# A change to a kernel

A Trainium2 kernel in raw Bass for eight cores. Each change is traced through the code before it is run; then its result is given, and at the end why.

## The inputs

The reference program's inputs, by name, type and shape, before any split over the cores:

~~~text
L0_attn_x: float32 [2, 4096, 2048]
L0_attn_w_dq: float32 [2048, 128]
L0_attn_gamma_q: float32 [128]
L0_attn_w_uq: float32 [128, 2048]
L0_attn_w_dkv: float32 [2048, 192]
L0_attn_gamma_kv: float32 [128]
L0_attn_w_ukv: float32 [128, 1280]
L0_attn_w_o: float32 [4096, 2048]
L0_ffn_w_up: float32 [4096, 2048]
L0_ffn_w_down: float32 [2048, 4096]
~~~

## The kernel

This version passes the check below. Parts that the changes do not touch are left out, as marked.

~~~python
import contextlib
import numpy as np
import ml_dtypes
import concourse.bass as bass
import concourse.mybir as mybir
from concourse.bass_utils import run_bass_kernel_spmd
F32 = mybir.dt.float32
BF16 = mybir.dt.bfloat16
FP16 = mybir.dt.float16
I32 = mybir.dt.int32
I16 = mybir.dt.int16
AF = mybir.ActivationFunctionType
# ... lines 13 to 15 left out
B, S, D = 2, 4096, 2048
# ... lines 17 to 34 left out
    def up(self, sem, *name, by=1):
        self.n[sem] = self.n.get(sem, 0) + by
        if name:
            self.at[(sem,) + name] = self.n[sem]
# ... lines 39 to 62 left out
PAIRS = attention_pairs()
LAST_OF = {p.n: k for k, p in enumerate(PAIRS) if p.last}
UNIT_AT = {28 + 4 * u: u for u in range(64)}
SUM_AT = {}
for _k in range(48):
    _at = 20 + 16 * _k // 3
    while _at in SUM_AT or PAIRS[_at].diag:
        _at += 1
    SUM_AT[_at] = _k
STREAM = [("x", k) for k in range(32)]
for k in range(16):
    STREAM += [("wo", 2 * k), ("ws", 3 * k), ("wo", 2 * k + 1), ("ws", 3 * k + 1), ("ws", 3 * k + 2)]
N5 = len(STREAM)
for k in range(48, 64):
    STREAM.append(("ws", k))
    if k in (51, 54, 57, 60):
        STREAM.append(("wf", (k - 51) // 3))
STREAM += [("wf", k) for k in range(4, NPC)]
SLOT, LAND, PRIOR = {}, {}, {}
_uses, _user = [0] * 6, [None] * 6
for _p, _it in enumerate(STREAM):
    _s = _p % 5 if _p < N5 else (_p - N5) % 3
    SLOT[_it], PRIOR[_it] = _s, _user[_s]
    _uses[_s] += 1
    _user[_s] = _it
    LAND[_it] = 16 * _uses[_s]
# ... lines 89 to 95 stand in the diff
RING_END = {s: [it for it in STREAM[:N5] if SLOT[it] == s][-1] for s in (3, 4)}
def build_program():
    first = Counts()
    _write(first)
    second = Counts(first.at)
    return _write(second)
def _write(c):
    nc = bass.Bass("TRN2", target_bir_lowering=False,
                   detect_race_conditions=False)
    def din(name, shape, dtype=F32):
        return nc.dram_tensor(name, list(shape), dtype,
                              kind="ExternalInput").ap()
    x_pc = din("x_pc", (32, P, D))
    x_own = din("x_own", (OWN * P, D))
    wdq_t = din("wdq_t", (P, 16 * CQ))
    wdkv_t = din("wdkv_t", (P, 16 * (CKV + KR)))
    wuq_p = din("wuq_p", (CQ, 2048))
    wuv_t = din("wuv_t", (P, 8 * CKV))
    wo_pc = din("wo_pc", (32, P, D))
    w_pc = din("w_pc", (NPC, P, D))
    consts_f = din("consts_f", (P, NCF))
    consts_b = din("consts_b", (P, NCB), BF16)
    ropeK = din("ropeK", (NCH, P, 256))
    out_own = nc.dram_tensor("out_own", [OWN * P, D], F32,
                             kind="ExternalOutput").ap()
    x1_dram = nc.dram_tensor("x1_dram", [OWN * P, D], F32,
# ... lines 122 to 125 left out
    with top:
# ... lines 127 to 227 left out
        ps = top.enter_context(nc.psum_tensor("ps", [P, 4096], F32))
# ... lines 229 to 248 left out
        pe4_, dve4_, act4_, pool4_ = sem("ffn_pe"), sem("ffn_dve"), sem("ffn_act"), sem("ffn_pool")
        NCONST = 2 * 16
        FEW, EARLY = 5, 8
        BOUNDS = ((0, FEW), (FEW, OWN))
        BOUND_BANK = (1, 6)
        NORM_BANK = {("q", r): 6 if r == 7 else 4 for r in range(NCH)}
        assert LAST_OF[3] == EARLY - 1 and all(PAIRS[k].width <= 512 for k in range(1, EARLY, 2))
        def slot_bank(n):
            return 2 if n < 4 else 4 + n % 2
        def norm_bank(n):
            return 6 if n < 4 else 7
        SUMS_AT, SPREAD_AT = {}, {}
        for n_ in range(32):
            k_ = LAST_OF[n_] + 2 if n_ >= 4 else EARLY + 3 * n_
            SUMS_AT.setdefault(k_, []).append(n_)
            SPREAD_AT.setdefault(k_ + 2, []).append(n_)
        def order(oc):
            if oc == 3:
                for p_ in range(3):
                    yield from ((2 * p_, 0), (2 * p_ + 1, 0), (2 * p_, 1), (2 * p_ + 1, 1))
                yield from ((6, 0), (6, 1), (7, 0), (7, 1))
            else:
                for half in range(2):
                    for q in range(OWN):
                        yield q, half
        UP_BANK = ((4, 5, 0, 1), (2, 3, 6, 7))
# ... lines 275 to 288 stand in the diff
            if n in SIGNED:
                e.wait_ge(act4_, c("act", "wq", n))
            else:
                e.wait_ge(pool4_, c("pool", "wq", n))
        def consumed(e, item):
            kind, k = item
            if kind == "x":
                e.wait_ge(pool1, c("pool1", "x", k))
            elif kind == "wo":
                e.wait_ge(pool2, c("pool2", "wo", k))
            elif kind == "ws" and k < 48:
                e.wait_ge(dve2, c("dve2", "ws", k))
            elif kind == "ws":
                e.wait_ge(act3, c("act3", "ws", k))
            else:
                rounded(e, k)
        def landed(e, item):
            e.wait_ge(ring_landed[SLOT[item]], LAND[item])
        with nc.Block() as blk:
            @blk.sync
            def _(s):
                sources = {"x": x_pc, "wo": wo_pc, "ws": w_pc, "wf": w_pc}
                def piece(item):
                    if PRIOR[item]:
                        consumed(s, PRIOR[item])
                    s.dma_start(out=ring[SLOT[item]][:], in_=sources[item[0]][item[1]]
# ... lines 315 to 343 left out
                for t in range(OWN - 1):
                    s.wait_ge(dve4_, c("dve", "out", t))
                    s.dma_start(out=out_own[t * P:(t + 1) * P, :], in_=y2[t][:]).then_inc(out_stored, 16)
                for k in range(2):
                    s.wait_ge(dve4_, c("dve", "out7", k))
# ... lines 349 to 352 left out
            def _(p):
                for n in range(32):
# ... lines 355 to 357 left out
                    src = ring[SLOT[("x", n)]]
                    p.tensor_copy(ap3(xo[n % 4], 0, [[512, P], [P, 4], [32, 4], [1, 32]]),
                                  ap3(src, 0, [[D, P], [512, 4], [P, 4], [1, 32]])).then_inc(pool1, 1)
                    c.up("pool1")
                    p.tensor_copy(xT[n % 6][:], src[:]).then_inc(pool1, 1)
# ... lines 363 to 399 left out
                        p.wait_ge(pe1, c("pe1", "qn", NCH - 1))
                    p.tensor_copy(wob[n % 4][:], ring[SLOT[("wo", n)]][:]).then_inc(pool2, 1)
                    c.up("pool2", "wo", n)
                def clip(n):
                    if n >= 40:
                        p.wait_ge(pe4_, c("pe", "w", n - 8))
                    elif n in (34, 35):
                        p.wait_ge(pe4_, c("pe", "p", FAST[-1], 3))
                    elif n in (32, 33):
                        p.wait_ge(pe4_, c("pe", "w", n - 6))
                        p.wait_ge(pool4_, c("pool", "s", 3, n - 6))
                    elif n >= 36:
                        p.wait_ge(pe4_, c("pe", "w", n - 8))
                    elif n >= 6:
                        p.wait_ge(pe4_, c("pe", "w", n - 6))
                    elif n == 4:
                        p.wait_ge(dve3, c("dve3", "xq", 7))
                        p.wait_ge(spilled[7], 16)
                    p.wait_ge(dve4_, c("dve", "wint", n))
                    p.tensor_scalar((wqh if n < 32 else wq)[wslot(n)][:], ringi[SLOT[("wf", n)]][:], 1.0, -1.0,
                                    op0=ALU.min, op1=ALU.max).then_inc(pool4_, 1)
                    c.up("pool", "wq", n)
                def own():
                    p.wait_ge(pool4_, c.now("pool"))
                def wsums(g):
# ... lines 425 to 431 stand in the diff
                    for k, (out, one, other, op) in enumerate(((s1, a21, a22, ALU.add), (a21, a11, a21, ALU.subtract),
                                                               (s2, a22, a21, ALU.subtract), (s4, a12, s2, ALU.subtract))):
                        for i, n in enumerate(both):
                            if k == 0:
                                rounded(p, n)
                            else:
                                p.wait_ge(pool4_, c("pool", "s", k - 1, n))
                            p.tensor_tensor(out[i], one[i], other[i], op=op).then_inc(pool4_, 1)
                            c.up("pool", "s", k, n)
                def xsums(t):
                    p.wait_ge(dve3, c("dve3", "xT", t + 4))
                    p.wait_ge(act3, c("act3", "xT", t + 4))
                    if t == 0:
                        for i in range(4):
                            p.wait_ge(spilled[i], 16)
                    b11, b21, b12, b22 = (ap3(xqA, (t + 4 * half) * D + odd * P, [[OWN * D, P], [2 * P, 8], [1, P]])
                                          for half in range(2) for odd in range(2))
                    t1, t2, t3, t4 = (ap3(xs[i], t * P, [[4096, P], [512, 8], [1, P]]) for i in range(4))
                    p.tensor_tensor(t1, b12, b11, op=ALU.subtract).then_inc(pool4_, 1)
                    c.up("pool")
                    own()
                    p.tensor_tensor(t2, b22, t1, op=ALU.subtract).then_inc(pool4_, 1)
                    c.up("pool")
                    p.tensor_tensor(t3, b22, b12, op=ALU.subtract).then_inc(pool4_, 1)
                    c.up("pool")
                    own()
                    p.tensor_tensor(t4, b21, t2, op=ALU.subtract).then_inc(pool4_, 1)
                    c.up("pool", "xs", t)
                for n in range(4):
                    clip(n)
                p.wait_ge(spilled[4], 16)
                p.wait_ge(dve3, c("dve3", "xq", 4))
                p.dma_start(out=y1[7][:], in_=x_own[7 * P:8 * P, :]).then_inc(xres_landed[7], 16)
                xsums(0)
                xsums(1)
                clip(4)
# ... lines 468 to 477 stand in the diff
            @blk.tensor
            def _(e):
                def main(r, k):
                    at0 = (r % 2) * 1024
                    if r == 0 and k == 0:
                        e.wait_ge(dve1, c("dve1", "wdkv"))
                        e.wait_ge(act1, c("act1", "wdq"))
                    if r >= 2 and k == 0:
                        e.wait_ge(dve1, c("dve1", "cqT", r - 2))
                    n = 4 * r + k
                    e.wait_ge(pool1, c("pool1", "x", n))
                    for q_ in range(4):
                        dc = 4 * k + q_
                        for j in range(4):
                            if j == 2:
                                e.matmul(ps[:, at0 + 384:at0 + 512],
                                         xo[n % 4][:, q_ * P:(q_ + 1) * P],
                                         wdqb[:, dc * P:(dc + 1) * P], start=False, stop=dc == 15)
                            o_ = at0 + (j // 2) * 512 + (j % 2) * 192
                            i = e.matmul(ps[:, o_:o_ + 192], xT[n % 6][:, q_ * 512 + j * P:q_ * 512 + (j + 1) * P],
                                         wdkvb[:, dc * 192:(dc + 1) * 192], start=dc == 0 and j % 2 == 0,
                                         stop=dc == 15 and j == 3)
                    i.then_inc(pe1, 1)
                    c.up("pe1", "x", n)
                def turn(r):
# ... lines 503 to 611 left out
                def values(k):
# ... lines 613 to 625 left out
                    for a, (kt, j, o_, w) in enumerate(p_.tiles):
                        dst = ap3(ps, ob + 32 * j, [[4096, P], [P, 4], [1, P - 32 * j]]) if j else ps[:, ob:ob + 512]
                        i = e.matmul(dst, zt[:, kt * P:(kt + 1) * P], E[k % 3][:, o_:o_ + w],
# ... lines 629 to 752 left out
                def up(kb, half):
                    ic, b, g = kb // 4, kb % 4, kb // 2
                    bnk = UP_BANK[half][b]
                    if ic:
                        e.wait_ge(dve4_, c("dve", "h", *LAST_USER[kb, half]))
                    else:
                        e.wait_ge(dve3, c("dve3", "xT", 4 * half + 3))
                        e.wait_ge(act3, c("act3", "xT", 4 * half + 3))
                        if bnk < 4:
                            e.wait_ge(dve3, c("dve3", "y", 7, bnk))
                        elif bnk == 7:
                            e.wait_ge(dve4_, c("dve", "sd"))
                    last = b % 2 == 1 and half == 1
                    for k in range(16):
                        n = 2 * g + k // 8
                        if k % 8 == 0:
                            rounded(e, n)
                        at0 = (b % 2 * 2 + k % 2) * 512 + k % 8 // 2 * P
                        i = e.matmul(bank(bnk), wqh[n % 6][:, at0:at0 + P],
                                     ap3(xqA, half * 4 * D + k * P, [[OWN * D, P], [D, 4], [1, P]]),
                                     start=k == 0, stop=k == 15)
                        if last and k % 8 == 7:
                            i.then_inc(pe4_, 1)
                            c.up("pe", "w", n)
                        if k == 8 and (kb, half) == (28, 1):
                            turn_largest(0)
                        elif k == 8 and (kb, half) == (29, 1):
                            spread_scale(0)
                    if not last:
                        i.then_inc(pe4_, 1)
                        c.up("pe")
                    c.at[("pe", "up", kb, half)] = c.now("pe")
                def product(g, m):
# ... lines 786 to 792 stand in the diff
                        e.wait_ge(dve4_, c("dve", "h", 2 * g - 2, 1) if g - 1 in FAST else c("dve", "h", 2, 0))
                    elif m == 3:
                        e.wait_ge(dve4_, c("dve", "sum", g, 22))
                    else:
                        e.wait_ge(act4_, c("act", "part", g, {6: 1, 7: 6, 4: 7}[m]))
                    if m == 6 and g == FAST[0]:
                        e.wait_ge(pool4_, c("pool", "xs", 3))
                    for k in range(8):
                        n, k2 = 2 * g + k // 4, k % 4
                        if k2 == 0:
                            if m <= 2:
                                rounded(e, n)
                            elif m == 6:
                                e.wait_ge(pool4_, c("pool", "s", 2, n))
                            elif m == 3:
                                e.wait_ge(pool4_, c("pool", "s", 3, n))
                        at0 = weights[1] * 512 + k2 * P
                        w_ = (wqh[n % 6] if weights[0] == "q" else wsm[n % 4])[:, at0:at0 + P]
                        if rows[0] == "t":
                            x_ = xs[rows[1]][:, k * 512:(k + 1) * 512]
                        else:
                            x_ = ap3(xqA, rows[1] * 4 * D + (2 * k + rows[2]) * P, [[OWN * D, P], [D, 4], [1, P]])
                        i = e.matmul(bank(bnk), w_, x_, start=m in (1, 2, 5) and k == 0,
                                     stop=k == 7, skip_group_check=True)
                    i.then_inc(pe4_, 1)
# ... lines 818 to 820 left out
                def turn_largest(half):
                    e.wait_ge(dve4_, c("dve", "hmx", half))
                    e.wait_ge(dve4_, c("dve", "h", 29, half))
# ... lines 824 to 826 left out
                    i.then_inc(pe4_, 1)
                    c.up("pe", "turn", half)
                def spread_scale(half):
                    e.wait_ge(dve4_, c("dve", "hscale", half))
                    e.wait_ge(dve4_, c("dve", "h", 28 + 2 * half, half))
# ... lines 832 to 834 left out
                    i.then_inc(pe4_, 1)
                    c.up("pe", "scale", half)
                def down_first(half):
                    for k in range(32):
# ... lines 839 to 841 left out
                        if k % 2 == 0:
                            e.wait_ge(act4_, c("act", "conv", half, k // 2))
                        for q in range(4 * half, 4 * half + 4):
                            if k == 0:
                                if q == 0:
                                    e.wait_ge(dve4_, c("dve", "turned", 0))
                                elif q == 3:
                                    e.wait_ge(dve4_, c("dve", "h", 28, 1))
                                elif q == 4:
                                    e.wait_ge(dve4_, c("dve", "turned", 1))
                                elif q == 5:
                                    e.wait_ge(dve4_, c("dve", "h", 31, 1))
                                elif q == 6:
                                    e.wait_ge(dve4_, c("dve", "round", 0, 15))
                                elif q == 7:
                                    e.wait_ge(dve4_, c("dve", "y", 0, 0))
                            i = e.matmul(bank(DOWN_BANK[0][q]), hT[:, k * 1024 + q * P:k * 1024 + (q + 1) * P],
                                         wq[wslot(n)][:, k % 4 * 512:(k % 4 + 1) * 512], start=k == 0, stop=k == 31)
                            if k == 31:
                                i.then_inc(pe4_, 1)
                                c.up("pe", "down", 0, q, 1)
                        if half == 1 and k % 4 == 3:
                            if k < 31:
                                i.then_inc(pe4_, 1)
# ... lines 866 to 872 left out
                def down(oc, q, half):
                    if half == 0:
                        if oc > 1:
                            e.wait_ge(dve4_, c("dve", "y", oc - 1, q))
                        elif q == 3:
                            e.wait_ge(dve4_, c("dve", "round", 1, 15))
                        else:
                            e.wait_ge(dve4_, c("dve", "y", 0, q + 1 if q < 3 else q))
                    for k in range(16):
                        n = 32 + oc * 8 + half * 4 + k // 4
                        if k % 4 == 0:
                            rounded(e, n)
                        kb = half * 16 + k
                        i = e.matmul(bank(DOWN_BANK[oc][q]), hT[:, kb * 1024 + q * P:kb * 1024 + (q + 1) * P],
                                     wq[wslot(n)][:, k % 4 * 512:(k % 4 + 1) * 512],
                                     start=half == 0 and k == 0, stop=half == 1 and k == 15)
                        if q == 7 and k % 4 == 3:
                            i.then_inc(pe4_, 1)
                            c.up("pe", "w", n)
                    if q < 7:
                        i.then_inc(pe4_, 1)
                        c.up("pe")
                    c.at[("pe", "down", oc, q, half)] = c.now("pe")
                for half in range(2):
                    for kb in range(4):
                        up(kb, half)
                        if (kb, half) == (2, 0):
                            xturn(7)
                        elif (kb, half) == (1, 1):
                            e.wait_ge(dve3, c("dve3", "wtd"))
# ... lines 903 to 908 stand in the diff
                        product(g, 2)
                        product(g, 6)
                    else:
                        product(g - 1, 3)
                        product(g, 6)
                        product(g, 2)
                    product(g, 7)
                    product(g, 5)
                    product(g, 4)
                product(FAST[-1], 3)
                for half in range(2):
                    for kb in range(28, 32):
                        up(kb, half)
                down_first(0)
                down_first(1)
                for oc in range(1, 4):
                    for q, half in order(oc):
                        down(oc, q, half)
            @blk.vector
            def _(v):
                def done1(ins, *name):
                    ins.then_inc(dve1, 1)
                    c.up("dve1", *name)
                def own1():
                    v.wait_ge(dve1, c.now("dve1"))
                done1(v.memset(onesf[:], 1.0))
# ... lines 935 to 942 left out
                def norm(r):
# ... lines 944 to 955 left out
                    done1(v.tensor_scalar(var, var, float(EPS), None, op0=ALU.add), "var", r)
# ... lines 957 to 971 left out
                    for odd in range(2):
                        done1(v.tensor_tensor(ap3(krb, odd, half), here[odd], ap3(kt, odd, half),
                                              op=ALU.add if odd else ALU.subtract), *(("krope", r) if odd else ()))
# ... lines 975 to 977 left out
                    for k, o_ in enumerate(spots):
                        dst = zt[:, (4 * r + k) * P:(4 * r + k + 1) * P] if k < 4 else cqb[:]
                        done1(v.tensor_scalar(dst, ps[:, o_:o_ + P], mvA[:, 2 * k:2 * k + 1], mvA[:, 2 * k + 1:2 * k + 2],
# ... lines 981 to 992 left out
                def qrope(r):
# ... lines 994 to 1005 left out
                    done1(v.tensor_tensor(ap3(qtok, 96, [[D, P], [P, H], [1, 32]]),
                                          here, ap3(qt, 0, [[512, P], [32, H], [1, 32]]), op=ALU.add), "qrope", r)
# ... lines 1008 to 1082 left out
                def wsums(k):
                    item = ("ws", k)
                    landed(v, item)
                    done2(v.tensor_reduce(wsum[:, k:k + 1], ring[SLOT[item]][:], axis=AX.X, op=ALU.add,
                                          apply_absolute_value=True), "ws", k)
# ... lines 1088 to 1096 left out
                for k in range(EARLY, len(PAIRS) + 5):
# ... lines 1098 to 1112 left out
                    if k in SUM_AT:
                        wsums(SUM_AT[k])
# ... lines 1115 to 1119 left out
                def done(ins, *name):
                    ins.then_inc(dve4_, 1)
                    c.up("dve", *name)
                def scale(out, k, dn, own):
                    dn(v.tensor_scalar(sc[:, k:k + 1], out, float(EPS), None, op0=ALU.max))
                    own()
                    dn(v.reciprocal(sc[:, 16 + k:17 + k], sc[:, k:k + 1]))
                    own()
                def wint(n):
                    landed(v, ("wf", n))
                    s_ = SLOT[("wf", n)]
                    done(v.tensor_scalar(ringi[s_][:], ring[s_][:], (rsupv if n < 32 else rsdnv)[:], None, op0=ALU.mult),
                         "wint", n)
                def wmean(which, s, rs, dn, own, *name):
                    dn(v.tensor_scalar(s[:], bank(7)[:, 0:1], 1.0 / float(IFF * D), float(EPS), op0=ALU.mult, op1=ALU.max))
                    own()
                    dn(v.reciprocal(rs[:], s[:]), *name)
                    own()
# ... lines 1138 to 1146 left out
                done3(v.tensor_reduce(wt[:, 0:1], wsum[:, 0:32], axis=AX.X, op=ALU.add), "wtu")
                for t in range(OWN):
                    for k in range(4):
# ... lines 1150 to 1154 left out
                        done3(v.tensor_tensor(cols, bank(k), cols, op=ALU.add), "y", t, k)
# ... lines 1156 to 1162 left out
                    done3(v.bn_aggr(mv1[:, 2 * t:2 * t + 2], bst1[:, t * 24:t * 24 + 24]))
                    own3()
                    done3(v.tensor_scalar(r_, r_, float(EPS), None, op0=ALU.add), "var", t)
                    v.wait_ge(act3, c("act3", "rstd", t))
                    done3(v.tensor_scalar(y1[t][:], y1[t][:], m_, r_, op0=ALU.subtract, op1=ALU.mult), "x1", t)
                    own3()
                    done3(v.tensor_reduce(sc[:, 32 + t:33 + t], y1[t][:], axis=AX.X, op=ALU.max, apply_absolute_value=True))
                    own3()
                    scale(sc[:, 32 + t:33 + t], t, done3, own3)
                    done3(v.tensor_scalar(sc[:, 16 + t:17 + t], sc[:, 16 + t:17 + t], 127.0, None, op0=ALU.mult))
                    own3()
                    done3(v.tensor_scalar(xq[t][:], y1[t][:], sc[:, 16 + t:17 + t], 1536.0, op0=ALU.mult, op1=ALU.add),
                          "xq", t)
                    if 1 <= t <= 6:
                        xcopy(t - 1)
                        wint(t - 1)
                done3(v.tensor_scalar(sq1[:], sc[:, 0:8], supv[:], 1.0 / 127.0, op0=ALU.mult, op1=ALU.mult))
                own3()
                done3(v.tensor_tensor(sq1[:], sq1[:], sq1[:], op=ALU.mult))
                own3()
                done3(v.tensor_scalar(sq127[:], sq1[:], 127.0, None, op0=ALU.mult))
                v.wait_ge(act3, c("act3", "ws", 63))
                done3(v.tensor_reduce(wt[:, 2:3], wsum[:, 32:64], axis=AX.X, op=ALU.add), "wtd")
                own3()
                def own():
# ... lines 1188 to 1194 stand in the diff
                        done(v.tensor_tensor(so_far, bank(bnk), so_far, op=ALU.max))
                    else:
                        v.wait_ge(spilled[6], 16)
                        done(v.tensor_scalar(so_far, bank(bnk), 0.0, None, op0=ALU.max))
                    grown[half] = c.now("dve")
# ... lines 1200 to 1213 stand in the diff
                    v.wait_ge(act4_, c("act", "part", g, copy))
                    if which == 22:
                        own()
                    done(v.tensor_tensor(bank(dst), bank(src), part[PART_OF(g, copy)][:], op=ALU.add), "sum", g, which)
                    own()
                    square(kb, half, dst)
                def factors(half):
                    rows = slice(4 * half, 4 * half + 4)
                    big, step, factor = (sc[:, o_ + 4 * half:o_ + 4 * half + 4] for o_ in (40, 8, 24))
                    v.wait_ge(pe4_, c("pe", "turn", half))
                    done(v.tensor_reduce(big, ap3(ps, TURN_BANK[half] * 512, [[4096, P], [P, 4], [1, P]]), axis=AX.X, op=ALU.max),
                         "turned", half)
                    own()
                    done(v.tensor_tensor(step, big, big, op=ALU.mult))
                    own()
                    done(v.tensor_tensor(step, step, sq1[:, rows], op=ALU.mult))
                    own()
                    done(v.tensor_scalar(step, step, float(EPS), None, op0=ALU.max))
                    own()
                    done(v.reciprocal(factor, step))
                    own()
                    done(v.tensor_tensor(factor, factor, sq127[:, rows], op=ALU.mult), "hscale", half)
                    done(v.tensor_scalar(srow2[:, rows], step, sdnv[:], 1.0 / 127.0, op0=ALU.mult, op1=ALU.mult))
                def hround(half, k):
                    if k == 0:
                        v.wait_ge(pe4_, c("pe", "scale", half))
                        own()
                    at0 = k * 2048 + half * 512
                    spot = [[32 * 1024, P], [1024, 2], [1, 512]]
                    done(v.tensor_tensor(ap3(hTi, at0, spot), ap3(hT, at0, spot),
                                         ap3(ps, SCALE_BANK[half] * 512, [[4096, P], [0, 2], [1, 512]]), op=ALU.mult),
                         "round", half, k)
                def down(oc, q):
                    v.wait_ge(pe4_, c("pe", "down", oc, q, 1))
                    if oc == 0:
                        v.wait_ge(res_landed[q], 16)
                    cols = y2[q][:, oc * 512:(oc + 1) * 512]
                    done(v.scalar_tensor_tensor(cols, bank(DOWN_BANK[oc][q]), srow2[:, q:q + 1], cols, op0=ALU.mult, op1=ALU.add),
                         "y", oc, q)
                    own()
                    done(v.bn_stats(bst[:, q * 24 + oc * 6:q * 24 + oc * 6 + 6], cols))
                for j in range(8):
                    if j in (1, 3, 7):
                        wint(6 + j // 2 - j // 7)
                    if j == 0:
                        xcopy(7)
                    plain(j % 4, j // 4)
                    if j == 5:
# ... lines 1262 to 1267 stand in the diff
                    else:
                        wint(2 * g + 5)
                    summed(g, 11)
                    wint(2 * g + 6)
                    summed(g, 22)
                    summed(g, 21)
                    wint(2 * g + 7)
                summed(FAST[-1], 12)
                for j in range(8):
                    if 2 <= j <= 4:
                        wint(32 + j)
                    if j == 4:
                        factors(0)
                    plain(28 + j % 4, j // 4)
                    if j == 4:
                        hround(0, 0)
                    elif j == 5:
                        hround(0, 1)
                        hround(0, 2)
                    elif j == 6:
                        hround(0, 3)
                        wint(37)
                for k in range(4, 16):
                    hround(0, k)
                    if k == 5:
                        wint(38)
                    elif k == 7:
                        wint(39)
                    elif k == 9:
                        factors(1)
                for k in range(5):
                    hround(1, k)
                for q in range(4):
                    down(0, q)
                    hround(1, 5 + q)
                for k in range(9, 16):
                    if k < 12:
                        wint(31 + k)
# ... lines 1306 to 1308 left out
                for oc in range(4):
                    for q in range(OWN):
                        if oc or q >= 4:
                            down(oc, q)
                        for n in wint_after.get((oc, q), ()):
                            wint(n)
                        if oc == 3:
                            own()
                            done(v.bn_aggr(mv[:, q * 2:q * 2 + 2], bst[:, q * 24:q * 24 + 24]))
                            own()
                            done(v.tensor_scalar(mv[:, q * 2 + 1:q * 2 + 2], mv[:, q * 2 + 1:q * 2 + 2], float(EPS), None,
                                                 op0=ALU.add), "mv", q)
                            v.wait_ge(act4_, c("act", "rstd", q))
                            own()
# ... lines 1323 to 1329 left out
            def _(a):
# ... lines 1331 to 1425 left out
                def wsums(k):
                    item = ("ws", k)
                    landed(a, item)
                    done3(a.activation(ring[SLOT[item]][:], ring[SLOT[item]][:], AF.Abs, accum_out=wsum[:, k:k + 1]), "ws", k)
# ... lines 1430 to 1433 left out
                for k in rest[-1]:
                    wsums(k)
                for t in range(OWN):
# ... lines 1437 to 1445 left out
                    for k in rest.get(t, ()):
                        wsums(k)
                    a.wait_ge(dve3, c("dve3", "x1", t))
                    a.dma_start(out=x1_dram[t * P:(t + 1) * P, :], in_=y1[t][:]).then_inc(spilled[t], 16)
                def done(ins, *name):
                    ins.then_inc(act4_, 1)
                    c.up("act", *name)
                def sign(n, part_):
                    cols = slice(part_ * 1024, part_ * 1024 + 1024)
                    if part_ == 0:
                        a.wait_ge(dve4_, c("dve", "wint", n))
                        a.wait_ge(pe4_, c("pe", "w", n - 6))
                        if (n - 6) // 2 in FAST:
                            a.wait_ge(pool4_, c("pool", "s", 3, n - 6))
                    done(a.activation(wqh[n % 6][:, cols], ringi[SLOT[("wf", n)]][:, cols], AF.Sign), *(("wq", n) if part_ else ()))
                def relu(kb, half, bnk):
                    i = TURN_OF[kb, half]
                    if i >= 2:
                        a.wait_ge(dve4_, c("dve", "h", *SQUARED[i - 2]))
                    done(a.activation(rl[i % 2][:], bank(bnk), AF.Relu), "relu", kb, half)
                def plain(kb, half):
                    a.wait_ge(pe4_, c("pe", "up", kb, half))
                    relu(kb, half, UP_BANK[half][kb % 4])
                def summed(g, which):
                    kb, half = 2 * g + which // 10 - 1, which % 10 - 1
                    if which == 21:
                        a.wait_ge(pe4_, c("pe", "p", g, 4))
                    else:
                        a.wait_ge(dve4_, c("dve", "sum", g, which))
                    relu(kb, half, {11: D_BANK, 12: B_BANK, 21: A_BANK[g % 2], 22: E_BANK}[which])
                def copied(g, m):
                    a.wait_ge(pe4_, c("pe", "p", g, m))
                    if m == 7:
                        a.wait_ge(dve4_, c("dve", "sum", g, 11))
                    elif g - 1 in FAST:
                        a.wait_ge(dve4_, c("dve", "sum", g - 1, 12 if m == 6 else 22))
                    done(a.activation(part[PART_OF(g, m)][:], bank(A_BANK[g % 2]), AF.Copy), "part", g, m)
                def hconvert(half, k):
                    a.wait_ge(dve4_, c("dve", "round", half, k))
                    at0 = k * 2048 + half * 512
                    spot = [[32 * 1024, P], [1024, 2], [1, 512]]
                    done(a.activation(ap3(hT, at0, spot), ap3(hTi, at0, spot), AF.Copy), "conv", half, k)
                def reload(t):
                    a.wait_ge(pe4_, c("pe", "p", FAST[-1], 4) if t < 4 else c("pe", "up", 31, (t - 4) // 2))
                    a.wait_ge(spilled[t], 16)
                    a.dma_start(out=y2[t][:], in_=x1_dram[t * P:(t + 1) * P, :]).then_inc(res_landed[t], 16)
                for j in range(8):
# ... lines 1493 to 1498 stand in the diff
                    if g - 1 in FAST:
                        summed(g - 1, 12)
                    copied(g, 6)
                    sign(2 * g + 4, 1)
                    summed(g, 11)
                    copied(g, 7)
                    sign(2 * g + 5, 0)
                    summed(g, 22)
                    summed(g, 21)
                    sign(2 * g + 5, 1)
                summed(FAST[-1], 12)
                for j in range(8):
                    plain(28 + j % 4, j // 4)
                    if j < 4:
                        reload(j)
                    elif j == 4:
                        reload(4)
                        reload(5)
                    elif j == 5:
                        hconvert(0, 0)
                        hconvert(0, 1)
                    elif j == 6:
                        hconvert(0, 2)
                reload(6)
                reload(7)
# ... lines 1524 to 1526 left out
                for q in range(OWN):
                    var = mv[:, q * 2 + 1:q * 2 + 2]
                    a.wait_ge(dve4_, c("dve", "mv", q))
                    done(a.activation(var, var, AF.Ln))
                    a.wait_ge(act4_, c.now("act"))
                    done(a.activation(var, var, AF.Exp, scale=-0.5), "rstd", q)
                a.wait_ge(dve4_, c("dve", "off7"))
# ... lines 1534 to 1536 left out
                for k in range(2, 4):
                    a.wait_ge(act4_, c("act", "out7", k))
# ... lines 1539 to 1543 left out
def _host_inputs(inputs, core):
# ... lines 1545 to 1551 left out
    up = np.asarray(inputs["L0_ffn_w_up"], np.float32)
# ... lines 1553 to 1560 left out
    own = _own_rows(cc)
# ... lines 1562 to 1579 left out
    tq = np.stack([Cq[own], Sq[own]]).reshape(2, OWN, P, QR).transpose(2, 1, 0, 3).reshape(P, OWN * 64)
# ... lines 1581 to 1584 left out
    return {
        "x_pc": x_pc,
        "x_own": np.ascontiguousarray(xs[own]),
# ... lines 1588 to 1608 left out
~~~

## The check

Each version is built for the chip and then run in the instruction-level simulator with its race detector on. The run must end, and the outputs must be finite and agree with the reference within bounds. A version can fail by a data race, a semaphore race, a deadlock, NaN or inf, wrong values, a read of memory that it has not written, or a refusal by the build. The simulator fills memory that was never written with NaN and refuses most reads of bytes that still belong to an earlier tile.

## Change 1, to the kernel above

~~~diff
--- before.py
+++ after.py
@@ -89,7 +89,7 @@
 DOWN_SLOT = (2, 3, 6, 7, 4, 5, 0, 1)
 def wslot(n):
     return n % 6 if n < 32 else DOWN_SLOT[(n - 32) % 8]
-FAST = range(2, 14)
+FAST = range(3, 14)
 SIGNED = range(2 * FAST[0] + 4, 2 * FAST[-1] + 6)
 PRODUCTS = {1: (("q", 0), ("x", 0, 0)), 2: (("q", 1), ("x", 0, 1)), 3: (("s", 2), ("x", 1, 1)),
             4: (("q", 3), ("t", 3)), 5: (("s", 0), ("t", 0)), 6: (("s", 1), ("t", 1)), 7: (("q", 2), ("t", 2))}
@@ -275,14 +275,14 @@
         A_BANK, B_BANK, D_BANK, E_BANK = (4, 5), 0, 1, 2
         def PART_OF(g, m):
             return {1: 0, 7: 0, 6: 1}[m]
-        SQUARED = [(kb, half) for half in range(2) for kb in range(4)]
+        SQUARED = [(kb, half) for kbs in ((0, 1, 2, 3), (4, 5)) for half in range(2) for kb in kbs]
         for g_ in FAST:
             SQUARED += [(2 * g_ - 2, 1)] * (g_ - 1 in FAST) + [(2 * g_, 0), (2 * g_ + 1, 1), (2 * g_ + 1, 0)]
         SQUARED += [(2 * FAST[-1], 1)] + [(kb, half) for half in range(2) for kb in range(28, 32)]
         assert len(set(SQUARED)) == len(SQUARED) == 64
         TURN_OF = {block: i for i, block in enumerate(SQUARED)}
-        LAST_USER = {(28, 0): (25, 0), (29, 0): (27, 0), (30, 0): (26, 1), (31, 0): (26, 0),
-                     (28, 1): (27, 1), (29, 1): (1, 1), (30, 1): (2, 1), (31, 1): (3, 1)}
+        LAST_USER = {(4, 0): (0, 0), (5, 0): (1, 0), (4, 1): (0, 1), (5, 1): (1, 1), (28, 0): (25, 0), (29, 0): (27, 0), (30, 0): (26, 1), (31, 0): (26, 0),
+                     (28, 1): (27, 1), (29, 1): (5, 1), (30, 1): (2, 1), (31, 1): (3, 1)}
         TURN_BANK, SCALE_BANK = (5, 3), (4, 6)
         DOWN_BANK = ((5, 0, 1, 2, 3, 7, 4, 5),) + ((0, 1, 2, 6, 3, 7, 4, 5),) * 3
         def rounded(e, n):
@@ -425,7 +425,7 @@
                     both = (2 * g, 2 * g + 1)
                     if g - 2 in FAST:
                         p.wait_ge(pe4_, c("pe", "p", g - 2, 3))
-                    elif g - 1 in FAST:
+                    else:
                         p.wait_ge(spilled[5], 16)
                     a11, a12, a21, a22 = ([wqh[n % 6][:, q * 512:(q + 1) * 512] for n in both] for q in range(4))
                     s1, s2, s4 = ([wsm[n % 4][:, k * 512:(k + 1) * 512] for n in both] for k in range(3))
@@ -468,10 +468,9 @@
                 clip(5)
                 xsums(2)
                 xsums(3)
-                wsums(FAST[0])
-                clip(6)
-                clip(7)
-                for g in FAST[1:]:
+                for n in range(6, 2 * FAST[0] + 4):
+                    clip(n)
+                for g in FAST:
                     wsums(g)
                 for n in range(32, NPC):
                     clip(n)
@@ -786,7 +785,7 @@
                     weights, rows = PRODUCTS[m]
                     bnk = A_BANK[g % 2] if m in (1, 6, 7, 4) else D_BANK if m == 2 else B_BANK
                     if m == 1:
-                        e.wait_ge(dve4_, c("dve", "h", 2 * g - 3, 0) if g - 2 in FAST else c("dve", "h", g - 2, 0))
+                        e.wait_ge(dve4_, c("dve", "h", 2 * g - 3, 0) if g - 2 in FAST else c("dve", "h", 4 + g % 2, 0))
                     elif m == 2:
                         e.wait_ge(dve4_, c("dve", "h", 2 * g - 2, 0) if g - 1 in FAST else c("dve", "h", 3, 0))
                     elif m == 5:
@@ -903,6 +902,9 @@
                             e.wait_ge(act3, c("act3", "xT", 7))
                             e.matmul(bank(7)[:, 0:2], onesf[:], wt[:, 2:4], start=True, stop=True).then_inc(pe4_, 1)
                             c.up("pe", "sd")
+                for half in range(2):
+                    for kb in (4, 5):
+                        up(kb, half)
                 for g in FAST:
                     product(g, 1)
                     if g == FAST[0]:
@@ -1188,7 +1190,6 @@
                     v.wait_ge(dve4_, c.now("dve"))
                 grown = {}
                 def square(kb, half, bnk):
-                    v.wait_ge(act4_, c("act", "relu", kb, half))
                     so_far = hmx[:, half * 512:(half + 1) * 512]
                     if kb:
                         v.wait_ge(dve4_, grown[half])
@@ -1200,14 +1201,17 @@
                     if kb == 31:
                         c.at[("dve", "hmx", half)] = c.now("dve")
                     k = kb * 1024 + half * 512
+                    v.wait_ge(act4_, c("act", "relu", kb, half))
                     done(v.tensor_tensor(hT[:, k:k + 512], bank(bnk), rl[TURN_OF[kb, half] % 2][:], op=ALU.mult), "h", kb, half)
                 def plain(kb, half):
+                    v.wait_ge(pe4_, c("pe", "up", kb, half))
                     square(kb, half, UP_BANK[half][kb % 4])
                 def summed(g, which):
                     m, copy, src, dst = {11: (2, 1, D_BANK, D_BANK), 12: (3, 6, B_BANK, B_BANK),
                                          22: (5, 7, B_BANK, E_BANK), 21: (4, 0, 0, 0)}[which]
                     kb, half = 2 * g + which // 10 - 1, which % 10 - 1
                     if which == 21:
+                        v.wait_ge(pe4_, c("pe", "p", g, m))
                         square(kb, half, A_BANK[g % 2])
                         return
                     v.wait_ge(pe4_, c("pe", "p", g, m))
@@ -1262,6 +1266,10 @@
                         v.wait_ge(pe4_, c("pe", "sd"))
                         wmean("sd", sdnv, rsdnv, done, own, "sd")
                 done(v.tensor_copy(idenf[:], iden))
+                for j in range(4):
+                    plain(4 + j % 2, j // 2)
+                    if j in (0, 2):
+                        wint(9 + j // 2)
                 for g in FAST:
                     if g - 1 in FAST:
                         summed(g - 1, 12)
@@ -1493,6 +1501,9 @@
                     plain(j % 4, j // 4)
                     if j == 2:
                         xcopy(7)
+                for half in range(2):
+                    for kb in (4, 5):
+                        plain(kb, half)
                 for g in FAST:
                     copied(g, 1)
                     sign(2 * g + 4, 0)
~~~

### Trace

1. The diff, hunk by hunk.
 - `FAST` becomes `range(3, 14)`, so `SIGNED` is 10..31 instead of 8..31.
 - `SQUARED` gains blocks (4,5) for both halves, and `LAST_USER` gains (4,0), (5,0), (4,1), (5,1) and a new entry for (29,1).
 - Pool `wsums`: `elif g - 1 in FAST` becomes `else` for `spilled[5]`.
 - Pool: clips 6..9 come first, then `wsums(g)` for all of `FAST`.
 - PE `product`, m == 1: the non-FAST wait is `h` (4 + g % 2, 0).
 - PE: four new `up(kb, half)` calls with kb 4, 5.
 - DVE `square`: the `relu` wait moves from before the running max to before the `h` multiply. `plain` and `summed` 21 gain a PE wait.
 - DVE: four new `plain` calls with `wint(9)` and `wint(10)`. ACT: four new `plain` calls.

2. Does `SQUARED` still match the engine orders and the assert? Its length is 8 + 4 + 11*3 + 10 + 1 + 8 = 64. ACT runs (4,0), (5,0), (4,1), (5,1). DVE runs `plain(4 + j % 2, j // 2)`, the same order. At g = 3 the entries are (6,0), (7,1), (7,0), matching `summed` 11, 22, 21. The assert holds and `rl[i % 2]` alternates consistently.

3. PSUM banks of the new `up` calls. `UP_BANK` gives (4,0) bank 4, (5,0) bank 5, (4,1) bank 2 and (5,1) bank 3. `ic` is 1, so each waits for `h` of `LAST_USER`: (0,0) bank 4, (1,0) bank 5, (0,1) bank 2, (1,1) bank 3. All four match.

4. Banks of the first products. At g = 3, m == 1 uses A_BANK[1] = 5 and waits for h(5,0), bank 5. At g = 4 it uses bank 4 and waits for h(4,0). m == 2 at g = 3 uses bank 1 and waits for h(3,0), whose bank is 1. m == 5 uses bank 0 and waits for h(2,0), also bank 0. E_BANK = 2 is first written by DVE in `summed(3, 22)`, after DVE's own h(4,1), which waited for that relu, and after `own()`. At the tail, (29,1) uses bank 3, last used by (5,1). (28,0) with (25,0) and (29,0) with (27,0) remain right because g = 12 and 13 are unchanged.

5. Weight slots. `up(4, ·)` and `up(5, ·)` have g = 2, so n = 4, 5 in `wqh[4]` and `wqh[5]`, written by clips 4 and 5 and awaited by `rounded`. `wsums(2)`, which rewrote a21 in place, is gone, so the plain weights are intact. `up(5, 1)` has `last` true and posts ("pe","w",4) and ("pe","w",5). `sign(10)` and `sign(11)` wait for those before overwriting slots 4 and 5; (10 - 6)//2 = 2 is not in `FAST`, so no absent "s" name is looked up. Clips 8 and 9 wait for w 2 and w 3, posted by `up(3, 1)`. `rounded` sends n = 8, 9 to Pool, consistent with `SIGNED`.

6. `wsm` reuse. g = 3 writes slots 2, 3 and g = 4 writes slots 0, 1. Both take the `else` and wait for `spilled[5]`; `spilled[4]` was already awaited on Pool. The placement of `wsm` is left out. At g = 5, slots 2, 3 wait for ("pe","p",3,3), the last user of g = 3's sums.

7. Can the `wint` order deadlock? The DVE sequence is 6, 7, 8 (j = 1, 3, 7), then 9, 10, then 11 through the `else` at g = 3, then 12, 13. Nothing is skipped or repeated. wf 9 needs slot prior wf 6, meaning clip 6, which waits for w 0. wf 10 needs clip 7 and w 1. wf 11 needs clip 8 and w 2. wf 12 needs clip 9 and w 3. wf 13 needs `sign(10)`, which needs `wint(10)` and w 4 from `up(5, 1)`. All of these come before DVE's position, and Pool runs clips 6..9 before `wsums(3)`. No cycle appears in the printed lines.

8. The moved wait. Formerly `square` began with `v.wait_ge(act4_, c("act", "relu", kb, half))`, so ACT had finished reading the bank before DVE touched it. Now `plain` on DVE waits only for `c("pe", "up", kb, half)`, then issues `tensor_tensor(so_far, bank(bnk), so_far, op=ALU.max)`. ACT's `plain` waits for the same PE value and issues `activation(rl[i % 2][:], bank(bnk), AF.Relu)`. For (4,0) both read all 512 columns of bank 4, over all partitions, released by one increment. Does anything else order them? The DVE wait for `grown[half]` names an earlier DVE max. The ACT wait is for `h` of `SQUARED[i - 2]`, two blocks back. The relu wait now comes after the max. Nothing orders the pair.

9. Is a read against a read harmless? No value depends on their order, but the Trainium skill's PSUM page says that two engines in one bank and quadrant at once raise `PSUM_COLLISION`, reads against reads included, with ScalarE read against VectorE read measured on every execute. The same page says colliding readers mostly get wrong data.

10. How often does it occur? The first trip is (0,0): `tensor_scalar(so_far, bank(4), 0.0, ...)` beside relu on bank 4. That one also waits for `spilled[6]`, which does not name the relu. A middle trip is `summed(g, 21)`: DVE waits for ("pe","p",g,4), as ACT does, and both read A_BANK. In `summed` 11, 22 and 12, ACT starts on the DVE "sum" and DVE starts the max after `own()` on that same sum, so both are released together. The last trip, (31,1), has the same form in bank 7. All 64 blocks carry the exposure.

11. Do the other effects of the move hold? `h` still waits for relu, so `rl` is read after it is written. PE reuses a bank only after `h`; that increment follows DVE's max and relu's completion. `hmx` is touched on DVE in a chain through `grown`. The max reads a written bank because of the new PE waits, or the `own()` after the sum. Dataflow values are sound.

12. Weighing. Banks, slots, names, `wint` order and the `SQUARED` count all close on printed lines. One fault remains: ACT and DVE are released into the same PSUM bank together, with the only wait that separated them moved past the access. The forecast is a PSUM bank conflict, met first in the early `plain` blocks. The doubt is whether the race detector counts two reads of a bank; if it counts only pairs with a write, the version would pass.

Verdict before the run: it fails with a data race (chance of passing: 42 in 100).

### Result

The version failed with a data race.

~~~text
PsumBankConflict: PSUM bank conflict (core 0): DVE READ(ps) and the earlier Activation READ(ps) both use PSUM bank 4, partitions 0-31, and nothing orders them: the earlier instruction is Activation instruction #427 and engine DVE is only synchronized with Activation instructions through #425.
Prior Instruction I-11495 : ACT Activation out=[dt.float32@rl0_172_set:[[512, 128], [1, 512]]] in=[dt.float32@ps_set+2048:[[4096, 128], [1, 512]], 0, 1, 0] func=ActivationFunctionType.Relu  update:S[ffn_act]++1
Current Instruction I-9542 : DVE TensorScalarPtr out=[dt.float32@hmx_126_set:[[1024, 128], [1, 512]]] in=[dt.float32@ps_set+2048:[[4096, 128], [1, 512]], 0] op0=AluOpType.max reverse0=False op1=AluOpType.bypass reverse1=False apply_transpose=False is_tensor_scalar_addr=False is_scalar_tensor_tensor=False is_tensor_tensor_scan=False negate_second_output=False  update:S[ffn_dve]++1
~~~

## Trying a fix

Steps 8 to 10 found this. Bank 4 with `op0=AluOpType.max` over `hmx` is block (0,0), DVE instruction I-9542; Activation's Relu is #427, I-11495, beyond the #425 that DVE knows. The `relu` wait must precede both branches of the running max in `square`, covering every caller.

~~~diff
--- before.py
+++ after.py
@@ -1191,4 +1191,5 @@
                 grown = {}
                 def square(kb, half, bnk):
+                    v.wait_ge(act4_, c("act", "relu", kb, half))
                     so_far = hmx[:, half * 512:(half + 1) * 512]
                     if kb:
@@ -1202,5 +1203,4 @@
                         c.at[("dve", "hmx", half)] = c.now("dve")
                     k = kb * 1024 + half * 512
-                    v.wait_ge(act4_, c("act", "relu", kb, half))
                     done(v.tensor_tensor(hT[:, k:k + 512], bank(bnk), rl[TURN_OF[kb, half] % 2][:], op=ALU.mult), "h", kb, half)
                 def plain(kb, half):
~~~

Every DVE read in `square` now follows the completed relu of the same block, in `plain` and in all four `summed` forms. The relu never waits for its own block's max, so no cycle is added; the extra PE waits stay and are harmless. The four new plain blocks, their banks, weight slots and `wint` order close on printed lines. The remaining risk is a fault in left-out placement, such as `wsm`, that the first stop hid. Chance of passing: 90 in 100.

The patched version passed the check.

The run confirms that the relu wait, ahead of both forms of the running max, removes the reported conflict, and that no second fault shows under this check; the patched version was not run on a chip. The patch cures the fault. It gives up the overlap of a block's max with its own Relu, and keeps the rest of the change. The added PE waits in `plain` and `summed` 21 are now redundant, since each relu waits for the same PE increment.

## Why change 1 failed

The rule is in the message and on the Trainium skill's PSUM page: two engines may not be in one bank and quadrant at once, two reads included. That page measured overlapping ScalarE and VectorE reads colliding, with wrong data for most of them, so a chip could be harmed too where the two reads overlap (this kernel: not run). Before the change the relu wait at the top of `square` kept every max behind ACT's read of the bank.

The trace in hindsight. The forecast was right, and step 8 decided it. The result settles the doubt left in step 12: the detector does count two reads of one bank. Step 6 rested on the left-out placement of `wsm`; the patched version leaves those waits as the change wrote them and passes. Step 10's exposure of the other blocks follows from the code, but no run showed it, since the failing run stopped at the first.

To carry over. When a wait is moved later past accesses to PSUM, check each access it used to precede against the other engine's accesses to the same bank and quadrant, reads against reads included, because two that nothing orders can collide.
